# A change to a kernel

A Trainium2 kernel in raw Bass. Each change is traced through the code before it is run; then its result is given, and at the end why.

## The inputs

The reference program's inputs, by name, type and shape:

~~~text
x: float32 [16, 1024, 512]
ctx_1024: float32 [16, 64, 512]
fside_Bx16_0: float32 [16, 16]
L0_xattn_ln1_w: float32 [512]
L0_xattn_ln1_b: float32 [512]
L0_xattn_ln2_w: float32 [512]
L0_xattn_ln2_b: float32 [512]
L0_xattn_Wq: float32 [512, 1024]
L0_xattn_Wkv: float32 [512, 2048]
L0_xattn_Wout: float32 [1024, 512]
L0_ffn_weight: float32 [512, 512]
L0_ffn_aux_weight1: float32 [512, 512]
L0_ffn_aux_weight2: float32 [512, 512]
L0_ffn_bias: float32 [512]
~~~

## The kernel

This version passes the check below. Parts that the changes do not touch are left out, as marked.

~~~python
from contextlib import ExitStack
import numpy as np
import concourse.bass as bass
from concourse import mybir
F32 = mybir.dt.float32
F32R = mybir.dt.float32r
ALU = mybir.AluOpType
ACT = mybir.ActivationFunctionType
AX_XY = mybir.AxisListType.XY
P = 128
BANK = 512
EPS = 1e-5
B, ROWS, D = 16, 1024, 512
CTX, H, DH = 64, 16, 64
INNER = H * DH
PAIRS = H // 2
DC = D // P
TPB = ROWS // P
T = B * TPB
RING = 8
SCALE = DH ** -0.5
assert DH == CTX == P // 2 and D == BANK and INNER == 2 * BANK and TPB == 8 == RING
# ... lines 23 to 28 stand in the diff
    xT_t = x_turned
    out_t = out.rearrange("b (n p) d -> (b n) p d", p=P)
    with ExitStack() as ctx:
        def sb(name, cols, dt=F32):
            return ctx.enter_context(nc.sbuf_tensor(name, [P, cols], dt))
        def sem(name):
            return ctx.enter_context(nc.semaphore(name))
        M_hi, M_lo = sb("M_hi", DC * INNER, F32R), sb("M_lo", DC * INNER, F32R)
        N_hi, N_lo = sb("N_hi", PAIRS * D, F32R), sb("N_lo", PAIRS * D, F32R)
# ... lines 38 to 55 stand in the diff
        var1, var2 = sb("var1", 1), sb("var2", 1)
        rs1, rs2 = sb("rs1", 1), sb("rs2", 1)
# ... lines 58 to 69 stand in the diff
        stage = [take(2 * D) for _ in range(3)]
        ctx_in = [take(D) for _ in range(3)]
# ... lines 72 to 92 stand in the diff
        def passes(eng, ps, pairs, wait_lo=None, last=True):
            n = 0
            for sh, _, mh, ml in pairs:
                for mv in (mh, ml):
                    mm = eng.matmul(ps, sh, mv, start=(n == 0), stop=False)
                    n += 1
            if wait_lo:
                wait_lo()
            for k, (_, sl, mh, _) in enumerate(pairs):
                mm = eng.matmul(ps, sl, mh, start=False, stop=(k == len(pairs) - 1))
            return mm
        RING_W = 5
        stage = stage + [stage_more[:, i * 2 * D:(i + 1) * 2 * D] for i in range(2)]
        wk_v = wkv.rearrange("(k p) (s n) -> s k p n", p=P, s=2)
        pairs_of = lambda w: w.rearrange("(g k p) n -> g p k n", p=P, k=2)
        A1, A2, W = pairs_of(aux1T), pairs_of(aux2), pairs_of(ffn_wT)
        WQ, WO = pairs_of(wqT), pairs_of(wout)
        chunks = []
# ... lines 111 to 119 stand in the diff
        CHUNKS = len(chunks)
        turn_bank, prod_ps = banks[0:4], banks[4:8]
        CTX_TILES = B * CTX // P
        pe_steps = [("mix", 0), ("mix", 1), ("turn", 0), ("w3", 0), ("w3", 1), ("turn", 1),
                    ("w3", 2), ("turn", 2), ("w3", 3), ("turn", 3)]
        steps = [("split", 0), ("split", 1), ("stats", 0), ("norm", 0), ("split", 2), ("split", 3),
                 ("center", 4), ("center", 5), ("split", 4), ("a12", 0), ("a12", 1), ("split", 5),
                 ("a12", 2), ("a12", 3), ("turn", 0), ("load", 3), ("stats", 1), ("norm", 1), ("split", 6),
# ... lines 128 to 145 stand in the diff
        CENTERED = {c: n for n, c in enumerate((4, 5, *range(WQ_FIRST, WQ_FIRST + 4)))}
        s_wbn, s_wag, s_wc = sem("s_wbn"), sem("s_wag"), sem("s_wc")
        s_bq, s_fold, s_fac = sem("s_bq"), sem("s_fold"), sem("s_fac")
        s_shi, s_slo = sem("s_shi"), sem("s_slo")
        s_cbn, s_cag, s_cv, s_crs, s_cz, s_czw, s_czb = (sem(n) for n in (
# ... lines 151 to 156 stand in the diff
                cut = lambda y: y.rearrange("p (k r) -> p k r", k=DC)
                return [cut(y[:, :])[:, :, i * P:(i + 1) * P] for y in (N_hi, N_lo)] + [cut(turn_bank[i % 4][:])]
            hi, lo, col = (Wq_hi, Wq_lo, 2048) if step == "a12" else (W3_hi, W3_lo, 0)
            return [y[:, col + i * D:col + (i + 1) * D] for y in (hi, lo)] + [prod_ps[i][:]]
        sems_of = {"a12": s_a12, "w3": s_w3, "turn": s_turn}
        ctx_t = ctx_rows.rearrange("(n p) d -> n p d", p=P)
        def setup_sp(sp):
# ... lines 164 to 168 left out
                sp.dma_start(dst, src).then_inc(s_stage[c % RING_W], 16)
            def load_row(row, dst, s):
# ... lines 171 to 176 stand in the diff
            load_chunk(2)
# ... lines 178 to 183 left out
            for step, i in steps:
# ... lines 185 to 191 left out
                if step == "w3" and i == 0:
# ... lines 193 to 195 left out
                    sp.dma_start(fs, fs_cols).then_inc(s_rows, 16)
                if step == "kv":
                    which, half, p = kv_where(i)
# ... lines 199 to 219 stand in the diff
            pool.memset(eps2[:], EPS).then_inc(s_const, 1)
            pool.wait_ge(s_const, 3)
            for step, i in steps:
# ... lines 223 to 226 left out
                if step == "norm":
# ... lines 228 to 231 left out
                    pool.tensor_tensor(z, z, ln1_w_row, ALU.mult).then_inc(s_czw, 1)
                    pool.wait_ge(s_czw, i + 1)
                    pool.tensor_tensor(z, z, ln1_b_row, ALU.add).then_inc(s_czb, 1)
                if step == "center":
                    n = CENTERED[i]
                    pool.wait_ge(s_wag, 2 * n + 2)
# ... lines 238 to 250 stand in the diff
                    if i in CENTERED:
                        act.wait_ge(s_wc, CENTERED[i] + 1)
                    else:
                        act.wait_ge(s_stage[i % RING_W], 16 * (i // RING_W + 1))
# ... lines 255 to 283 stand in the diff
                    dve.wait_ge(s_ctx[i % 3], 16 * (i // 3 + 1))
                    dve.bn_stats(bn1, ctx_in[i % 3]).then_inc(s_cbn, 1)
# ... lines 286 to 288 left out
                    dve.tensor_scalar(var1[:], mv1[:, 1:2], EPS, None, ALU.add).then_inc(s_cv, 1)
# ... lines 290 to 293 left out
                if step == "split":
                    _, hi, lo, col, _ = chunks[i]
# ... lines 296 to 319 left out
                if step == "center":
                    dve.wait_ge(s_stage[i % RING_W], 16 * (i // RING_W + 1))
                    if i >= WQ_FIRST:
                        dve.wait_ge(s_fold, i - WQ_FIRST + 1)
                    at_least(dve, s_wc, CENTERED[i] - 1)
                    for k in range(2):
                        n = 2 * CENTERED[i] + k
                        at_least(dve, s_wag, n)
                        dve.bn_stats(bn_w, stage[i % RING_W][:, k * D:(k + 1) * D]).then_inc(s_wbn, 1)
# ... lines 329 to 344 stand in the diff
                    ks = (2 * i, 2 * i + 1)
                    st = lambda y, k: y[:, k * D + m * P:k * D + (m + 1) * P]
                    mo = lambda y, k: y[:, k * D:(k + 1) * D]
# ... lines 348 to 351 left out
                    pe.wait_ge(s_slo, 2 * i + 2)
                    for m in range(4):
                        for k in ks:
                            pe.matmul(prod_ps[m][:], st(M_hi, k), mo(Wq_lo, k), start=False, stop=False)
                            mm = pe.matmul(prod_ps[m][:], st(M_lo, k), mo(Wq_hi, k), start=False, stop=(k == 3))
                        if i == 1:
                            mm.then_inc(s_a12[0], 1)
                if step == "w3":
# ... lines 360 to 363 left out
                    mo = lambda y, k: y[:, 2048 + k * D:2048 + (k + 1) * D]
                    passes(pe, prod_ps[i][:], [(st(M_hi, k), st(M_lo, k), mo(Wq_hi, k), mo(Wq_lo, k))
                                               for k in range(DC)]).then_inc(s_w3[0], 1)
                if step == "turn":
# ... lines 368 to 371 left out
                    for k in range(DC):
                        tr = pe.transpose(turn_bank[i % 4][:, k * P:(k + 1) * P], ctx_in[i % 3][:, k * P:(k + 1) * P], ident)
                    tr.then_inc(s_turn[0], 1)
# ... lines 375 to 394 stand in the diff
        s_kin, s_vin = sem("s_kin"), sem("s_vin")
# ... lines 396 to 402 stand in the diff
        s_sum, s_inv, s_p = two("s_sum"), two("s_inv"), two("s_p")
        s_pw, s_pr = two("s_pw"), two("s_pr")
        s_pt, s_pTh, s_pTl = two("s_pt"), two("s_pTh"), two("s_pTl")
# ... lines 406 to 434 stand in the diff
            src = kv_scratch[which].rearrange("q p b j -> b p q j")[bass.ds(b, 1)].rearrange("o p q j -> (o p) q j")
            sp.dma_start(kvf.rearrange("p (q j) -> p q j", j=CTX), src).then_inc(s, 16)
        def load_k(sp, b):
            at_least(sp, s_vp, b)
            load_kv(sp, 0, b, s_kin)
# ... lines 440 to 473 stand in the diff
        def m_ps(c, s):
            return fold_ps[c % 4][:].rearrange("p (i s a j) -> p i s a j", i=2, s=2, j=J2)[:, :, s]
        def m_part(y, c, dt=F32R):
            dc, g = m_where(c)
            cols = half_of(y[:, dc * INNER:(dc + 1) * INNER].bitcast(dt), g // 2)
            return cols.rearrange("p (a k j) -> p k a j", a=4, j=J2)[:, 2 * (g % 2):2 * (g % 2) + 2]
        def m_bank_read(pe, b8, c):
            if c % 2:
                pe.wait_ge(s_mlv, b8 + c // 2 + 1)
# ... lines 483 to 485 left out
        def fold_m_pe(pe, b8, cs, free=lambda c: None):
            for c in cs:
                if c == 0:
                    pe.wait_ge(s_kp, b8 // 8 + 1)
                if c < 4:
                    free(c)
                else:
                    m_bank_read(pe, b8, c - 4)
                dc, g = m_where(c)
                for i in range(2):
# ... lines 496 to 509 stand in the diff
                if c % 2 == 0:
                    k = c // 2
                    if k >= 2:
                        act.wait_ge(s_mlg, b8 + k - 1)
                    act.copy(in_pairs(m_cross[k % 2]), m_ps(c, 1)).then_inc(s_mq, 1)
                act.copy(m_part(M_hi, c), m_ps(c, 0)).then_inc(s_mh, 1)
        def m_dve(dve, b8, cs):
# ... lines 517 to 524 stand in the diff
                dve.tensor_tensor(rest, m_ps(c, 0), m_part(M_hi, c, F32), ALU.subtract).then_inc(s_mr, 1)
                if c % 2:
                    dve.wait_ge(s_mr, 2 * b8 + c + 1)
                    dve.tensor_tensor(m_part(M_lo, c), m_ps(c, 1), rest, ALU.add).then_inc(s_mlv, 1)
        def m_pool(pool, b8, ks):
            for k in ks:
                pool.wait_ge(s_mr, 2 * b8 + 2 * k + 1)
                pool.wait_ge(s_mq, b8 + k + 1)
                pool.tensor_tensor(m_part(M_lo, 2 * k), in_pairs(m_rest_g[k % 2]), in_pairs(m_cross[k % 2]),
                                   ALU.add).then_inc(s_mlg, 1)
        def fold_n_pe(pe, b8, ps, free):
            pe.wait_ge(s_vp, b8 // 8 + 1)
            for p in ps:
                if p < 4:
                    free(p)
# ... lines 540 to 546 stand in the diff
                act.copy(dst(c), fold_ps[c % 4][:]).then_inc(done, 1)
        def fold_lo(dve, b8, cs, produced, done, hi, lo):
# ... lines 549 to 562 stand in the diff
            act.activation(junk_ps[:], src, ACT.Identity, accum_out=st[:, 0:1]).then_inc(s_sum, 1)
            act.wait_ge(s_sum, u + 1)
            act.activation(st[:, 1:2], st[:, 0:1], ACT.Identity, scale=-1.0 / D).then_inc(s_mean, 1)
            act.wait_ge(s_mean, u + 1)
            act.activation(junk_ps[:], src, ACT.Square, bias=st[:, 1:2], accum_out=st[:, 2:3]).then_inc(s_sq, 1)
            act.wait_ge(s_sq, u + 1)
            at_least(act, s_rs, u)
            act.activation(var[:], st[:, 2:3], ACT.Identity, bias=eps[:], scale=mul / D).then_inc(s_var, 1)
# ... lines 571 to 573 left out
        def pow1(pool, u):
# ... lines 575 to 588 stand in the diff
                        attn=not known or 1 <= t <= T, x2=not known or 2 <= t <= T + 1, ffn=not known or t >= 3,
                        fold_m=m == 7 and (not known or t + 1 < T), fold_n=m == 0 and (not known or t < T),
                        more=not known or t + TPB < T)
        def ended(t, m):
            return not isinstance(t, int) or t >= 3
        def slot_sp(sp, t, m):
            has = parts(t, m)
            fetch = not isinstance(t, int) or t + 2 < T
# ... lines 597 to 604 stand in the diff
                load_v(sp, (t + 3) // 8)
            if has["x2"]:
                sp.wait_ge(s_x2w, 16 * (t - 1))
                for a in range(4):
                    src = x2_scratch[m % 2].rearrange("(g r) (a c) -> a r g c", g=4, a=4)[a]
                    dst = x2_moved[a * J2:(a + 1) * J2, :].rearrange("p (g c) -> p g c", g=4)
                    sp.dma_start(dst, src).then_inc(s_x2r, 16)
            if has["scores"]:
# ... lines 613 to 618 stand in the diff
                    for a in range(4):
                        src = p_scratch[m % 2].rearrange("(g r) (q a c) -> q a r g c", g=4, q=2, a=4)[q, a]
                        dst = half_of(p_moved, q)[a * J2:(a + 1) * J2, :].rearrange("p (g c) -> p g c", g=4)
                        sp.dma_start(dst, src).then_inc(s_pr[q], 16)
            if has["ffn"]:
                sp.wait_ge(s_y, t - 2)
                r = (m - 3) % RING
                sp.dma_start(out_t[bass.ds(t - 3, 1), :, :].rearrange("o p d -> (o p) d"), xr[r]).then_inc(s_xout[r], 16)
            if fetch:
                load_x(sp, t + 2, (m + 2) % RING)
        def slot_pe(pe, t, m):
            has = parts(t, m)
            first = isinstance(t, int) and t == 0
            if has["scores"]:
                pe.wait_ge(s_xTh, t + 1)
                for q in range(2):
# ... lines 635 to 642 left out
                    st = lambda y, k: y[:, k * P:(k + 1) * P]
                    passes(pe, S_ps[q][:], [(st(xT_hi, k), st(xT_lo, k), mo(M_hi, k), mo(M_lo, k)) for k in range(DC)],
                           (lambda: pe.wait_ge(s_xTl, t + 1)) if q == 0 else None).then_inc(s_sc[q], 1)
            def chain():
                pe.wait_ge(s_x2Th, t - 2)
                at_least(pe, s_fb, t - 3)
                st = lambda y, k: y[:, k * P:(k + 1) * P]
                mo = lambda y, k: y[:, k * D:(k + 1) * D]
                def before_lo():
                    if has["fold_m"]:
                        fold_m_pe(pe, t + 1, (0, 1), lambda c: pe.wait_ge(s_sb[c], t + 1))
# ... lines 654 to 662 stand in the diff
                at_least(pe, s_x2, t - 1)
                if m == 1:
                    pe.wait_ge(s_nl, t + 7)
            if first:
                fold_n_pe(pe, t, range(4), lambda c: pe.wait_ge(s_sb[c], t + 1) if c < 2 else None)
            folds = ((2, 3, 4), (5, 6, 7), (8, 9, 10, 11), (12, 13, 14, 15))
            for q in range(2):
# ... lines 670 to 677 stand in the diff
                        for mv in (N_hi, N_lo):
                            pe.matmul(O_ps[:], pT_hi[:, k * P:(k + 1) * P], n_cols(mv, k),
# ... lines 680 to 682 left out
                if has["attn"]:
                    pe.wait_ge(s_pTl[q], t)
                    for k in ks:
                        mm = pe.matmul(O_ps[:], pT_lo[:, k * P:(k + 1) * P], n_cols(N_hi, k), start=False, stop=(k == 7))
# ... lines 687 to 690 left out
        def slot_act(act, t, m):
# ... lines 692 to 701 left out
            if has["ffn"]:
                act.wait_ge(s_x2t, t - 2)
                at_least(act, s_f, t - 3)
                act.copy(x2T_hi[:], turned[:]).then_inc(s_x2Th, 1)
            if has["x2"]:
                act.wait_ge(s_x2, t - 1)
                layernorm_stats(act, xr[(m - 2) % RING], st2, var2, eps2, s_xsum2, s_mean2, s_sq2, s_var2, s_rs2, t - 2, 1.0)
            if has["scores"]:
                exp(0)
# ... lines 711 to 732 stand in the diff
                act.wait_ge(s_fb, t - 2)
                act.activation(hid, hid, ACT.Tanh).then_inc(s_th, 1)
# ... lines 735 to 738 left out
        def slot_dve(dve, t, m):
            has = parts(t, m)
            first = isinstance(t, int) and t == 0
            r2 = (m - 2) % RING
# ... lines 743 to 749 stand in the diff
                                         in1=half_of(bias, q), op0=ALU.mult, op1=ALU.add).then_inc(s_sb[q], 1)
            def maximum(q):
                dve.wait_ge(s_sb[q], t + 1)
                dve.tensor_reduce(row_max[m % 2][:, q * H2:(q + 1) * H2], heads(half_of(S[m % 2], q)), AX_XY,
                                  ALU.max).then_inc(s_mx[q], 1)
            def inverse_sums(q):
                hs = slice(q * H2, (q + 1) * H2)
                dve.wait_ge(s_ex[q], t + 1)
                dve.tensor_reduce(row_sum[m % 2][:, hs], heads(half_of(S[m % 2], q)), AX_XY, ALU.add).then_inc(s_sum[q], 1)
# ... lines 759 to 816 left out
            if ended(t, m):
# ... lines 818 to 820 left out
                dve.scalar_tensor_tensor(out=hid, in0=F_ps[:], scalar=rs2[:, 0:1], in1=ffn_bias_row[:],
# ... lines 822 to 831 stand in the diff
                fold_lo(dve, t, range(8), *N_fold)
        def slot_pool(pool, t, m):
            has = parts(t, m)
            def subtract_maximum(q):
                pool.wait_ge(s_mx[q], t + 1)
                for h in range(2):
                    s = half_of(S[m % 2], q)[:, h * 256:(h + 1) * 256].rearrange("p (s k j) -> p s k j", s=2, j=J2)
                    row = row_max[m % 2][:, q * H2 + 4 * h:q * H2 + 4 * h + 4].unsqueeze(1).unsqueeze(3)
                    last = pool.tensor_tensor(s, s, row.to_broadcast([P, 2, 4, J2]), ALU.subtract)
                last.then_inc(s_sub[q], 1)
            def normalise(q):
# ... lines 843 to 845 left out
                pool.tensor_tensor(s, s, inv, ALU.mult).then_inc(s_p[q], 1)
# ... lines 847 to 853 left out
                normalise(1)
# ... lines 855 to 861 stand in the diff
                at_least(pool, s_fb, t - 2)
# ... lines 863 to 865 left out
            if ended(t, m):
                pool.wait_ge(s_th, t - 2)
# ... lines 868 to 877 stand in the diff
            with eng.Fori(0, B - 1) as b:
# ... lines 879 to 882 left out
        with nc.Block() as block:
            @block.sync
            def _(sp):
# ... lines 886 to 889 left out
            @block.tensor
# ... lines 891 to 915 stand in the diff
                setup_pool(pool)
# ... lines 917 to 948 left out
~~~

## The check

Each version is built for the chip and then run in the instruction-level simulator with its race detector on. The run must end, and the outputs must be finite and agree with the reference within bounds. A version can fail by a data race, a semaphore race, a deadlock, NaN or inf, wrong values, a read of memory that it has not written, or a refusal by the build. The simulator fills memory that was never written with NaN and refuses most reads of bytes that still belong to an earlier tile. The race detector takes semaphore waits and drains, with what follows from them, as order. Queue order serves between TensorE's matmuls and transposes, except in the row-tile case below; on another engine it does not order a compute instruction's write after an earlier compute instruction's read, whatever the distance. It also counts as data races, when nothing orders them, two engines on one PSUM bank and 32-partition quadrant, reads included; two matmuls from different row tiles of one tiling mode into one bank and quadrant; and two Pool instructions in which different Q7 cores both read or both write the same 16 partitions, the cores being counted from each operand's start partition. A wait on an engine's compute instruction covers its earlier compute instructions. Most reads of SBUF or PSUM bytes last written under another tensor's name are refused, padding included.

## Change 1, to the kernel above

~~~diff
--- before.py
+++ after.py
@@ -23,6 +23,7 @@
 def build(nc, x, x_turned, ctx_rows, fs_cols, ln1_w, ln1_b, ln2_w, ln2_b, wqT, wkv, wout, ffn_wT, aux1T, aux2,
           ffn_bias, ident_in, out):
     p_scratch = nc.dram_tensor("p_scratch", (2, P, INNER), F32, kind="Internal").ap()
+    bias_scratch = nc.dram_tensor("bias_scratch", (B, INNER), F32, kind="Internal").ap()
     x2_scratch = nc.dram_tensor("x2_scratch", (2, P, D), F32, kind="Internal").ap()
     kv_scratch = nc.dram_tensor("kv_scratch", (2, PAIRS, P, B, CTX), F32, kind="Internal").ap()
     x_t = x.rearrange("b (n p) d -> (b n) p d", p=P)
@@ -38,18 +39,14 @@
         Wq_hi, Wq_lo = sb("Wq_hi", PAIRS * D, F32R), sb("Wq_lo", PAIRS * D, F32R)
         Wo_hi, Wo_lo = sb("Wo_hi", PAIRS * D, F32R), sb("Wo_lo", PAIRS * D, F32R)
         W3_hi, W3_lo = sb("W3_hi", DC * D, F32R), sb("W3_lo", DC * D, F32R)
-        bd = sb("bd", PAIRS * 2 * P, F32R)
-        ku_hi, ku_lo = sb("ku_hi", PAIRS * CTX, F32R), sb("ku_lo", PAIRS * CTX, F32R)
+        bdk, bdv = sb("bdk", PAIRS * 2 * P, F32R), sb("bdv", PAIRS * 2 * P, F32R)
         xT_hi, xT_lo = sb("xT_hi", D, F32R), sb("xT_lo", D, F32R)
         x2T_hi, x2T_lo = sb("x2T_hi", D, F32R), sb("x2T_lo", D, F32R)
         with nc.sbuf_tensor("stage_more", [P, 4 * D], F32) as stage_more:
             pass
         pT_hi, pT_lo = sb("pT_hi", INNER, F32R), sb("pT_lo", INNER, F32R)
         p_moved, x2_moved, turned = sb("p_moved", INNER), sb("x2_moved", D), sb("turned", D)
-        half_ones = [sb(f"half_ones{i}", P, F32R) for i in range(2)]
         ffn_bias_row = sb("ffn_bias_row", D)
-        F_fac = sb("F_fac", B * PAIRS)
-        U_fac = sb("U_fac", B * PAIRS)
         minus_half = sb("minus_half", 1)
         st1, st2 = sb("st1", 3), sb("st2", 3)
         eps1, eps2 = sb("eps1", 1), sb("eps2", 1)
@@ -58,12 +55,12 @@
         row_max = [sb(f"row_max{i}", H) for i in range(2)]
         row_sum = [sb(f"row_sum{i}", H) for i in range(2)]
         row_inv = [sb(f"row_inv{i}", 2 * H) for i in range(2)]
-        area = sb("area", 19 * D)
+        area = sb("area", 18 * D)
         def carve():
             at = [0]
             def take(cols):
                 at[0] += cols
-                assert at[0] <= 19 * D
+                assert at[0] <= 18 * D
                 return area[:, at[0] - cols:at[0]]
             return take
         take = carve()
@@ -72,21 +69,24 @@
         kv_out = [take(D) for _ in range(2)]
         ln1_w_row, ln1_b_row, ln2_w_row, ln2_b_row = (take(D) for _ in range(4))
         ident, fs, bq, bn1, bn_w, mv1, mv_w = (take(n) for n in (P, B * PAIRS, PAIRS, 6, 6, 2, 8))
+        F_fac, U_fac = take(B * PAIRS), take(B * PAIRS)
+        ku, bias_out = ctx_in[0:2], ln2_b_row
+        head_ones = bdv[:, 0:P]
+        ku_hi, ku_lo = (x2T_hi, x2T_lo), (xT_hi, xT_lo)
         take = carve()
         xr = [take(D) for _ in range(4)]
         S = [take(INNER) for _ in range(2)]
-        xT = [take(D) for _ in range(2)]
-        hid = take(D)
+        xT, hid = take(D), take(D)
         bias = take(INNER)
-        kvf, kus = take(PAIRS * CTX), take(PAIRS * CTX)
+        kvf, m_rest = take(PAIRS * CTX), take(PAIRS * CTX)
         xr = xr + [take(D) for _ in range(RING - 4)]
         m_rest_v, m_cross, m_rest_g = ([y[:, i * 2 * P:(i + 1) * 2 * P] for i in range(2)]
-                                       for y in (kus, S[0][:, 0:BANK], S[0][:, BANK:INNER]))
+                                       for y in (m_rest, S[0][:, 0:BANK], S[0][:, BANK:INNER]))
         banks = [ctx.enter_context(nc.psum_tensor(f"bank{i}", [P, BANK], F32)) for i in range(8)]
         S_ps = banks[0:2]
-        spare_ps, junk_ps, O_ps, F_ps = banks[4:8]
+        junk_ps, O_ps, F_ps = banks[5:8]
         fold_ps = banks[0:4]
-        bias_ps = (O_ps, spare_ps)
+        kb_ps = banks[0:2]
         def at_least(eng, s, n):
             if not isinstance(n, int) or n > 0:
                 eng.wait_ge(s, n)
@@ -111,9 +111,9 @@
         for g in range(2):
             chunks += [(A1[g], M_hi, M_lo, g * 1024, None), (A2[g], Wq_hi, Wq_lo, g * 1024, None)]
         chunks += [(W[g], M_hi, M_lo, 2048 + g * 1024, None) for g in range(2)]
-        chunks += [(wk_v[0, k], Wo_hi, Wo_lo, k * 1024, None) for k in range(4)]
-        WV_FIRST = len(chunks)
-        chunks += [(wk_v[1, k], M_hi, M_lo, k * 1024, "w3") for k in range(4)]
+        chunks += [(wk_v[1, k], Wo_hi, Wo_lo, k * 1024, None) for k in range(4)]
+        WK_FIRST = len(chunks)
+        chunks += [(wk_v[0, k], M_hi, M_lo, k * 1024, "w3") for k in range(4)]
         WQ_FIRST = len(chunks)
         chunks += [(WQ[g], Wq_hi, Wq_lo, g * 1024, "w3") for g in range(4)]
         chunks += [(WO[g], Wo_hi, Wo_lo, g * 1024, "k") for g in range(4)]
@@ -128,18 +128,20 @@
                  ("stats", 2), ("norm", 2), ("w3", 0), ("split", 7), ("w3", 1), ("turn", 1), ("load", 4),
                  ("stats", 3), ("norm", 3), ("split", 8), ("w3", 2), ("turn", 2), ("load", 5), ("split", 9),
                  ("w3", 3), ("turn", 3), ("load", 6), ("stats", 4), ("norm", 4)]
-        beside = {0: [("split", 10), ("stats", 5), ("norm", 5)], 1: [("split", 11)],
-                  2: [("turn", 4), ("load", 7), ("stats", 6), ("norm", 6)], 3: [("split", 12)],
-                  4: [("turn", 5), ("stats", 7), ("norm", 7)], 5: [("split", 13)], 6: [("turn", 6)], 8: [("turn", 7)],
-                  18: [("factors", 0)], 21: [("k0", 0)], 29: [("x0", 0)]}
+        beside = {0: [("split", 10), ("stats", 5), ("norm", 5)], 1: [("split", 11), ("load", 7), ("stats", 6), ("norm", 6)],
+                  2: [("turn", 4), ("stats", 7), ("norm", 7)], 3: [("split", 12)], 4: [("turn", 5)],
+                  5: [("turn", 6), ("split", 13)], 6: [("turn", 7)],
+                  15: [("factors", 0)], 24: [("k0_load", 0)], 28: [("k0", 0)], 29: [("x0", 0)]}
         for g in range(4):
             beside[(9, 10, 12, 14)[g]] = [("fold", g), ("center", WQ_FIRST + g)]
             beside[11 + 2 * g] = [("split", WQ_FIRST + g)]
-            beside[25 + g] = [("split", WQ_FIRST + 4 + g)]
+            beside[(20, 22, 25, 27)[g]] = [("split", WQ_FIRST + 4 + g)]
         for n in range(4 * PAIRS):
-            pe_steps += [("kv", n)] + ([("turn", 4 + n // 2)] if n in (1, 3, 5, 7) else [])
+            pe_steps += [("kv", n)] + ([("turn", {1: 4, 3: 5, 4: 6, 6: 7}[n])] if n in (1, 3, 4, 6) else [])
+            pe_steps += [("kb", n - 18)] if n >= 18 else []
             steps += [("kv", n)] + beside.get(n, [])
-        kv_where = lambda n: ((n // 8) % 2, n // 16, n % 8)
+        pe_steps += [("kb", 14), ("kb", 15)]
+        kv_where = lambda n: (1 - n // 16, (n // 8) % 2, n % 8)
         s_const, s_ones, s_ident, s_ln1, s_rows = (sem(n) for n in ("s_const", "s_ones", "s_ident", "s_ln1", "s_rows"))
         s_stage = [sem(f"s_stage{i}") for i in range(RING_W)]
         s_ctx = [sem(f"s_ctx{i}") for i in range(3)]
@@ -151,6 +153,7 @@
             "s_cbn", "s_cag", "s_cv", "s_crs", "s_cz", "s_czw", "s_czb"))
         s_a12, s_w3, s_turn = ([sem(f"{n}{w}") for w in ("", "_hi", "_lo")] for n in ("s_a12", "s_w3", "s_turn"))
         s_kv, s_kvo = sem("s_kv"), sem("s_kvo")
+        s_ku, s_kuh, s_kul, s_kb, s_kbo, s_kbst = (sem(n) for n in ("s_ku", "s_kuh", "s_kul", "s_kb", "s_kbo", "s_kbst"))
         s_kvst = [sem(f"s_kvst{i}") for i in range(2)]
         def evacuated(step, i):
             if step == "turn":
@@ -171,6 +174,13 @@
                 sp.dma_start(dst, row.rearrange("(a n) -> a n", a=1).to_broadcast([P, D])).then_inc(s, 16)
             def load_ctx(i):
                 sp.dma_start(ctx_in[i % 3], ctx_t[i]).then_inc(s_ctx[i % 3], 16)
+            def store_bias(k):
+                half, p = k // 8, k % 8
+                sp.wait_ge(s_kbo, k + 1)
+                for h in range(2):
+                    rows = bias_scratch[half * 8:half * 8 + 8].rearrange(
+                        "b (q h s k j) -> q k h b s j", q=2, h=2, s=2, k=4)[p // 4, p % 4, h:h + 1]
+                    sp.dma_start(rows, bias_out[h * DH:h * DH + 1, :].rearrange("o (b s j) -> o b s j", b=8, s=2)).then_inc(s_kbst, 16)
             load_chunk(0)
             load_chunk(1)
             load_ctx(0)
@@ -199,21 +209,24 @@
                     sp.wait_ge(s_kvo, i + 1)
                     sp.dma_start(kv_scratch[which, p, :, half * 8:half * 8 + 8, :],
                                  kv_out[i % 2].rearrange("p (b j) -> p b j", b=8)).then_inc(s_kvst[i % 2], 16)
-                if step == "k0":
+                if step == "kv" and i >= 18:
+                    store_bias(i - 18)
+                if step == "k0_load":
                     for q in s_kvst:
-                        sp.wait_ge(q, 16 * 4)
-                    sp.wait_ge(s_fold, 4)
+                        sp.wait_ge(q, 16 * 12)
                     load_k(sp, 0)
                 if step == "x0":
                     sp.wait_ge(s_slo, CHUNKS)
                     load_x(sp, 0, 0)
                     load_x(sp, 1, 1)
-                    sp.wait_ge(s_bq, 2 * 4)
-                    load_xT(sp, 0, 0)
+            load_v(sp, 0)
+            sp.wait_ge(s_kb, 2 * PAIRS)
+            load_xT(sp, 0)
+            store_bias(14)
+            store_bias(15)
             for q in s_kvst:
                 sp.wait_ge(q, 16 * 16)
-            load_xT(sp, 1, 1)
-            load_v(sp, 0)
+            load_bias(sp, 0)
         def setup_pool(pool):
             pool.memset(minus_half[:], -0.5).then_inc(s_const, 1)
             pool.memset(eps1[:], EPS * EPS).then_inc(s_const, 1)
@@ -238,13 +251,16 @@
                     rows = stage[i % RING_W].rearrange("p (k d) -> p k d", k=2)
                     means = mv_w.rearrange("p (i k s) -> p i k s", i=2, k=2)[:, n % 2, :, 0:1].to_broadcast([P, 2, D])
                     pool.tensor_tensor(rows, rows, means, ALU.subtract).then_inc(s_wc, 1)
-                if step == "k0":
-                    pool.wait_ge(s_fac, 3)
-                    k_prepare_pool(pool, 0)
-                    ku_split_lo(pool, 0)
-                if step == "x0":
-                    pow1(pool, 0)
+                if step == "kv" and i >= 16:
+                    k = i - 16
+                    pool.wait_ge(s_kuh, k + 1)
+                    pool.tensor_tensor(ku_lo[k % 2][:], ku[k % 2], ku_hi[k % 2][:].bitcast(F32), ALU.subtract).then_inc(s_kul, 1)
+            pow1(pool, 0)
         def setup_act(act):
+            def bias_evacuate(k):
+                act.wait_ge(s_kb, k + 1)
+                at_least(act, s_kbst, 32 * k)
+                act.copy(bias_out, kb_ps[k % 2][:]).then_inc(s_kbo, 1)
             for step, i in steps:
                 if step == "split":
                     _, hi, _, col, gate = chunks[i]
@@ -255,29 +271,38 @@
                     if gate == "w3":
                         act.wait_ge(s_w3[0], 4)
                     if gate == "k":
-                        act.wait_ge(s_kv, 24)
+                        act.wait_ge(s_kv, 16)
                     act.copy(hi[:, col:col + 1024], stage[i % RING_W]).then_inc(s_shi, 1)
                 if step in sems_of:
                     made, to_hi, _ = sems_of[step]
                     hi, _, ps = evacuated(step, i)
                     act.wait_ge(made, i + 1)
                     act.copy(hi, ps).then_inc(to_hi, 1)
-                if step == "kv":
+                if step == "kv" and i < 16:
                     act.wait_ge(s_kv, i + 1)
                     at_least(act, s_kvst[i % 2], 16 * (i // 2))
                     act.copy(kv_out[i % 2], prod_ps[i % 4][:]).then_inc(s_kvo, 1)
+                if step == "kv" and i >= 16:
+                    k = i - 16
+                    act.wait_ge(s_ku, k + 1)
+                    at_least(act, s_kb, k - 1)
+                    act.copy(ku_hi[k % 2][:], ku[k % 2]).then_inc(s_kuh, 1)
+                    if k >= 2:
+                        bias_evacuate(k - 2)
                 if step == "k0":
                     k_prepare_act(act, 0)
                 if step == "x0":
                     act.wait_ge(s_const, 3)
                     ln1_stats(act, 0, 0)
+            bias_evacuate(14)
+            bias_evacuate(15)
         def setup_dve(dve):
+            for y in (bdk, bdv):
+                dve.memset(y[:].bitcast(F32), 0.0).then_inc(s_ones, 1)
+            dve.wait_ge(s_ones, 2)
             for half in range(2):
-                dve.memset(half_ones[half][:].bitcast(F32), 0.0).then_inc(s_ones, 1)
-            dve.memset(bd[:].bitcast(F32), 0.0).then_inc(s_ones, 1)
-            dve.wait_ge(s_ones, 3)
-            for half in range(2):
-                dve.memset(half_ones[half][half * DH:(half + 1) * DH, :].bitcast(F32), 1.0).then_inc(s_ones, 1)
+                own = slice(half * DH, (half + 1) * DH)
+                dve.memset(bdv[own, own].bitcast(F32), 1.0).then_inc(s_ones, 1)
             for step, i in steps:
                 if step == "stats":
                     at_least(dve, s_cz, i)
@@ -329,16 +354,32 @@
                         dve.wait_ge(s_wbn, n + 1)
                         dve.bn_aggr(mv_w[:, 2 * (n % 4):2 * (n % 4) + 2], bn_w).then_inc(s_wag, 1)
                 if step == "factors":
-                    dve.tensor_scalar(F_fac[:], fs, SCALE, SCALE, ALU.mult, ALU.add).then_inc(s_fac, 1)
+                    dve.tensor_scalar(F_fac, fs, SCALE, SCALE, ALU.mult, ALU.add).then_inc(s_fac, 1)
                     dve.wait_ge(s_fac, 1)
-                    v = lambda a: a[:].rearrange("p (b q) -> p b q", q=PAIRS)
+                    v = lambda a: a.rearrange("p (b q) -> p b q", q=PAIRS)
                     dve.tensor_tensor(v(U_fac), v(F_fac), bq.unsqueeze(1).to_broadcast([P, B, PAIRS]),
                                       ALU.mult).then_inc(s_fac, 1)
                     dve.wait_ge(s_fac, 2)
-                    dve.scalar_tensor_tensor(out=U_fac[:], in0=fs, scalar=SCALE, in1=U_fac[:],
+                    dve.scalar_tensor_tensor(out=U_fac, in0=fs, scalar=SCALE, in1=U_fac,
                                              op0=ALU.mult, op1=ALU.add).then_inc(s_fac, 1)
+                if step == "kv" and i >= 16:
+                    k = i - 16
+                    half, p = k // 8, k % 8
+                    if k == 0:
+                        dve.wait_ge(s_fac, 3)
+                        dve.wait_ge(s_turn[0], CTX_TILES)
+                    by_batch = lambda a: a.rearrange("p (b j) -> p b j", b=8)
+                    of_head = lambda a: a.rearrange("p (b q) -> p q b", q=PAIRS)[:, p, half * 8:half * 8 + 8].unsqueeze(
+                        2).to_broadcast([P, 8, CTX])
+                    dve.wait_ge(s_kv, i + 1)
+                    dve.wait_ge(s_kvo, i)
+                    at_least(dve, s_kul, k - 1)
+                    dve.tensor_tensor(by_batch(ku[k % 2]), by_batch(prod_ps[i % 4][:]), of_head(U_fac), ALU.mult).then_inc(s_ku, 1)
+                    dve.wait_ge(s_kvst[i % 2], 16 * (i // 2))
+                    dve.tensor_tensor(by_batch(kv_out[i % 2]), by_batch(prod_ps[i % 4][:]), of_head(F_fac),
+                                      ALU.mult).then_inc(s_kvo, 1)
                 if step == "k0":
-                    diag_lo(dve, s_kh, s_kp, 0)
+                    diag_lo(dve, bdk, s_kh, s_kp, 0)
         def setup_pe(pe):
             for step, i in pe_steps:
                 if step == "mix":
@@ -375,20 +416,26 @@
                 if step == "kv":
                     which, half, p = kv_where(i)
                     if i == 0:
-                        pe.wait_ge(s_slo, WV_FIRST)
-                    if i == 8:
+                        pe.wait_ge(s_slo, WK_FIRST)
+                    if i == 16:
                         pe.wait_ge(s_slo, WQ_FIRST)
-                    if i in (0, 16):
+                    if i in (0, 8):
                         pe.wait_ge(s_turn[2], 4 + 4 * half)
                     if i < 4:
                         pe.wait_ge(s_w3[2], i + 1)
                     else:
                         pe.wait_ge(s_kvo, i - 3)
-                    w = (M_hi, M_lo) if which else (Wo_hi, Wo_lo)
+                    w = (Wo_hi, Wo_lo) if which else (M_hi, M_lo)
                     st = lambda y, k: y[:, k * INNER + p * P:k * INNER + (p + 1) * P]
                     mo = lambda y, k: y[:, k * 1024 + half * BANK:k * 1024 + (half + 1) * BANK]
                     passes(pe, prod_ps[i % 4][:], [(st(w[0], k), st(w[1], k), mo(N_hi, k), mo(N_lo, k))
                                                    for k in range(DC)]).then_inc(s_kv, 1)
+                if step == "kb":
+                    pe.wait_ge(s_ones, 4)
+                    pe.wait_ge(s_kul, i + 1)
+                    at_least(pe, s_kbo, i - 1)
+                    pe.matmul(kb_ps[i % 2][:], head_ones, ku_hi[i % 2][:], start=True, stop=False)
+                    pe.matmul(kb_ps[i % 2][:], head_ones, ku_lo[i % 2][:], start=False, stop=True).then_inc(s_kb, 1)
         two = lambda name: [sem(f"{name}{i}") for i in range(2)]
         s_xin = [sem(f"s_xin{i}") for i in range(RING)]
         s_xout = [sem(f"s_xout{i}") for i in range(RING)]
@@ -396,7 +443,7 @@
         s_xsum1, s_mean1, s_sq1, s_var1, s_rs1 = (sem(n) for n in ("s_xsum1", "s_mean1", "s_sq1", "s_var1", "s_rs1"))
         s_xsum2, s_mean2, s_sq2, s_var2, s_rs2 = (sem(n) for n in ("s_xsum2", "s_mean2", "s_sq2", "s_var2", "s_rs2"))
         s_x2w, s_x2r, s_x2t = sem("s_x2w"), sem("s_x2r"), sem("s_x2t")
-        s_xT = two("s_xT")
+        s_xT = sem("s_xT")
         s_xTh, s_xTl = sem("s_xTh"), sem("s_xTl")
         s_x2Th, s_x2Tl = sem("s_x2Th"), sem("s_x2Tl")
         s_sc, s_sb, s_mx, s_sub, s_ex = two("s_sc"), two("s_sb"), two("s_mx"), two("s_sub"), two("s_ex")
@@ -406,29 +453,31 @@
         s_o, s_x2, s_f, s_fb, s_th, s_y = (sem(n) for n in ("s_o", "s_x2", "s_f", "s_fb", "s_th", "s_y"))
         s_m, s_mh, s_mr, s_mq, s_mlg, s_mlv = (sem(n) for n in ("s_m", "s_mh", "s_mr", "s_mq", "s_mlg", "s_mlv"))
         s_n, s_nh, s_nl = sem("s_n"), sem("s_nh"), sem("s_nl")
-        s_bi, s_bs = two("s_bi"), sem("s_bs")
-        s_ku, s_ks, s_kuh, s_kh, s_kp = (sem(n) for n in ("s_ku", "s_ks", "s_kuh", "s_kh", "s_kp"))
-        s_kul = sem("s_kul")
+        s_bin = sem("s_bin")
+        s_kh, s_kp = sem("s_kh"), sem("s_kp")
         s_vh, s_vp = sem("s_vh"), sem("s_vp")
         J2 = CTX // 2
         heads = lambda a: a.rearrange("p (h s k j) -> p h k s j", h=2, s=2, j=J2)
         half_of = lambda a, q: a[:, q * BANK:(q + 1) * BANK]
         H2 = H // 2
-        def diag(part, half):
+        def diag(bd, part, half):
             blocks = bd[half * DH:(half + 1) * DH, :].rearrange("p (q c) -> p q c", c=2 * P)
             return blocks[:, :, part * P + half * CTX:part * P + (half + 1) * CTX]
-        def bd_cols(p, part, n=1):
+        def bd_cols(bd, p, part, n=1):
             return bd[:, (2 * p + part) * P:(2 * p + part + n) * P]
         def dense(y, half):
             return y[half * DH:(half + 1) * DH, :].rearrange("p (q j) -> p q j", j=CTX)
-        def of_batch(y, b):
-            return y[:, bass.ds(b * PAIRS, PAIRS)].unsqueeze(2).to_broadcast([P, PAIRS, CTX])
         def load_x(sp, u, r):
             at_least(sp, s_xout[r], 2 * (u - r) if not isinstance(u, int) else 16 * (u // RING))
             sp.dma_start(xr[r], x_t[bass.ds(u, 1), :, :].rearrange("o p d -> (o p) d")).then_inc(s_xin[r], 16)
-        def load_xT(sp, u, r):
-            at_least(sp, s_xTl, u - 1)
-            sp.dma_start(xT[r], xT_t[bass.ds(u, 1), :, :].rearrange("o p c -> (o p) c")).then_inc(s_xT[r], 16)
+        def load_xT(sp, u):
+            at_least(sp, s_xTl, u)
+            sp.dma_start(xT, xT_t[bass.ds(u, 1), :, :].rearrange("o p c -> (o p) c")).then_inc(s_xT, 16)
+        def load_bias(sp, b):
+            at_least(sp, s_sb[1], 8 * b)
+            if isinstance(b, int) and b == 0:
+                sp.wait_ge(s_kbst, 32 * 16)
+            sp.dma_start(bias, bias_scratch[bass.ds(b, 1), :].to_broadcast([P, INNER])).then_inc(s_bin, 16)
         def x_loaded(eng, u, r):
             eng.wait_ge(s_xin[r], 2 * (u - r) + 16)
         def load_kv(sp, which, b, s):
@@ -440,34 +489,26 @@
         def load_v(sp, b):
             sp.wait_ge(s_kp, b + 1)
             load_kv(sp, 1, b, s_vin)
-        def k_prepare_pool(pool, b):
-            pool.wait_ge(s_kin, 16 * b + 16)
-            q = lambda a: a.rearrange("p (q j) -> p q j", j=CTX)
-            pool.tensor_tensor(q(kus), q(kvf), of_batch(U_fac, b), ALU.mult).then_inc(s_ku, 1)
-            pool.wait_ge(s_ku, b + 1)
-            pool.tensor_tensor(q(kvf), q(kvf), of_batch(F_fac, b), ALU.mult).then_inc(s_ks, 1)
-        def ku_split_lo(pool, b):
-            pool.wait_ge(s_kuh, b + 1)
-            pool.tensor_tensor(ku_lo[:], kus, ku_hi[:].bitcast(F32), ALU.subtract).then_inc(s_kul, 1)
-        def diag_lo(dve, s_hi, s_done, b):
+        def diag_lo(dve, bd, s_hi, s_done, b):
             dve.wait_ge(s_hi, b + 1)
             for half in range(2):
-                last = dve.tensor_tensor(diag(1, half), dense(kvf, half), diag(0, half).bitcast(F32), ALU.subtract)
+                last = dve.tensor_tensor(diag(bd, 1, half), dense(kvf, half), diag(bd, 0, half).bitcast(F32), ALU.subtract)
             last.then_inc(s_done, 1)
         def k_prepare_act(act, b):
-            at_least(act, s_bi[1], b)
-            act.wait_ge(s_ku, b + 1)
-            act.copy(ku_hi[:], kus).then_inc(s_kuh, 1)
-            at_least(act, s_n, 8 * b)
-            act.wait_ge(s_ks, b + 1)
+            act.wait_ge(s_kin, 16 * b + 16)
+            at_least(act, s_m, 16 * b)
+            if isinstance(b, int):
+                act.wait_ge(s_ones, 4)
             for half in range(2):
-                last = act.copy(diag(0, half), dense(kvf, half))
+                last = act.copy(diag(bdk, 0, half), dense(kvf, half))
             last.then_inc(s_kh, 1)
         def v_prepare_act(act, b):
             act.wait_ge(s_vin, 16 * b + 16)
-            act.wait_ge(s_m, 16 * b + 16)
+            if isinstance(b, int):
+                act.wait_ge(s_kb, 2 * PAIRS)
+            at_least(act, s_n, 8 * b)
             for half in range(2):
-                last = act.copy(diag(0, half), dense(kvf, half))
+                last = act.copy(diag(bdv, 0, half), dense(kvf, half))
             last.then_inc(s_vh, 1)
         m_where = lambda c: ((c // 2) % 4, 2 * (c // 8) + c % 2)
         in_pairs = lambda a: a.rearrange("p (i a j) -> p i a j", i=2, j=J2)
@@ -496,14 +537,9 @@
                     p = 2 * g + i
                     st = lambda y: y[:, p * D + dc * P:p * D + (dc + 1) * P]
                     ps = fold_ps[c % 4][:, i * 2 * P:(i + 1) * 2 * P]
-                    pe.matmul(ps, st(Wq_hi), bd_cols(p, 0, 2), start=True, stop=False)
-                    mm = pe.matmul(ps[:, 0:P], st(Wq_lo), bd_cols(p, 0), start=False, stop=True)
+                    pe.matmul(ps, st(Wq_hi), bd_cols(bdk, p, 0, 2), start=True, stop=False)
+                    mm = pe.matmul(ps[:, 0:P], st(Wq_lo), bd_cols(bdk, p, 0), start=False, stop=True)
                 mm.then_inc(s_m, 1)
-        def bias_pe(pe, b8):
-            pe.wait_ge(s_kul, b8 // 8 + 1)
-            for half in range(2):
-                pe.matmul(bias_ps[half][:], half_ones[half][:], ku_hi[:], start=True, stop=False)
-                pe.matmul(bias_ps[half][:], half_ones[half][:], ku_lo[:], start=False, stop=True).then_inc(s_bi[half], 1)
         def m_act(act, b8, cs):
             for c in cs:
                 act.wait_ge(s_m, 2 * b8 + c + 1)
@@ -517,8 +553,6 @@
             for c in cs:
                 k = c // 2
                 rest = in_pairs((m_rest_v if c % 2 else m_rest_g)[k % 2])
-                if c == 1:
-                    dve.wait_ge(s_kul, b8 // 8 + 1)
                 if k >= 2:
                     dve.wait_ge(s_mlv if c % 2 else s_mlg, b8 + k - 1)
                 dve.wait_ge(s_mh, 2 * b8 + c + 1)
@@ -540,7 +574,7 @@
                 else:
                     pe.wait_ge(s_nl, b8 + p - 3)
                 mo = lambda y: y[:, p * D:(p + 1) * D]
-                passes(pe, fold_ps[p % 4][:], [(bd_cols(p, 0), bd_cols(p, 1), mo(Wo_hi), mo(Wo_lo))]).then_inc(s_n, 1)
+                passes(pe, fold_ps[p % 4][:], [(bd_cols(bdv, p, 0), bd_cols(bdv, p, 1), mo(Wo_hi), mo(Wo_lo))]).then_inc(s_n, 1)
         def fold_hi(act, b8, cs, produced, done, dst):
             for c in cs:
                 act.wait_ge(produced, b8 + c + 1)
@@ -549,14 +583,6 @@
             for c in cs:
                 dve.wait_ge(produced, b8 + c + 1)
                 dve.tensor_tensor(lo(c), fold_ps[c % 4][:], hi(c).bitcast(F32), ALU.subtract).then_inc(done, 1)
-        def bias_copy(act, b8):
-            for half in range(2):
-                act.wait_ge(s_bi[half], b8 // 8 + 1)
-                for q in range(2):
-                    cols = half_of(bias, q).rearrange("p (h s k j) -> p h k s j", h=2, s=2, j=J2)[:, half]
-                    made = bias_ps[half][:].rearrange("p (q k s j) -> p q k s j", q=2, s=2, j=J2)[:, q]
-                    last = act.copy(cols, made)
-            last.then_inc(s_bs, 1)
         n_cols = lambda y, c: y[:, c * D:(c + 1) * D]
         N_fold = (s_nh, s_nl, lambda c: n_cols(N_hi, c), lambda c: n_cols(N_lo, c))
         def layernorm_stats(act, src, st, var, eps, s_sum, s_mean, s_sq, s_var, s_rs, u, mul):
@@ -575,14 +601,14 @@
             pool.wait_ge(s_var1, u + 1)
             at_least(pool, s_sb[1], u)
             pool.tensor_tensor(rs1[:], var1[:], minus_half[:], ALU.pow).then_inc(s_rs1, 1)
-        def xT_split_hi(act, u, r):
-            act.wait_ge(s_xT[r], 8 * (u - r) + 16)
+        def xT_split_hi(act, u):
+            act.wait_ge(s_xT, 16 * u + 16)
             at_least(act, s_sc[1], u)
-            act.copy(xT_hi[:], xT[r]).then_inc(s_xTh, 1)
-        def xT_split_lo(eng, u, r):
+            act.copy(xT_hi[:], xT).then_inc(s_xTh, 1)
+        def xT_split_lo(eng, u):
             eng.wait_ge(s_xTh, u + 1)
             at_least(eng, s_sc[1], u)
-            eng.tensor_tensor(xT_lo[:], xT[r], xT_hi[:].bitcast(F32), ALU.subtract).then_inc(s_xTl, 1)
+            eng.tensor_tensor(xT_lo[:], xT, xT_hi[:].bitcast(F32), ALU.subtract).then_inc(s_xTl, 1)
         def parts(t, m):
             known = isinstance(t, int)
             return dict(scores=not known or t < T, following=not known or t + 1 < T,
@@ -597,8 +623,8 @@
             if has["x2"]:
                 sp.wait_ge(s_x2, t - 1)
                 sp.dma_start(x2_scratch[m % 2], xr[(m - 2) % RING]).then_inc(s_x2w, 16)
-            if fetch:
-                load_xT(sp, t + 2, m % 2)
+            if has["more"] and m == 7:
+                load_bias(sp, (t + 1) // 8)
             if has["more"] and m == 3:
                 load_k(sp, (t + 5) // 8)
             if has["more"] and m == 5:
@@ -613,6 +639,10 @@
                 for q in range(2):
                     sp.wait_ge(s_p[q], t + 1)
                     sp.dma_start(p_scratch[m % 2][:, q * BANK:(q + 1) * BANK], half_of(S[m % 2], q)).then_inc(s_pw[q], 16)
+                if isinstance(t, int) and t == 0:
+                    load_xT(sp, 1)
+                if fetch:
+                    load_xT(sp, t + 2)
                 for q in range(2):
                     sp.wait_ge(s_pw[q], 16 * t + 16)
                     at_least(sp, s_pt[q], t)
@@ -654,9 +684,6 @@
                     pe.wait_ge(s_x2Tl, t - 2)
                 passes(pe, F_ps[:], [(st(x2T_hi, k), st(x2T_lo, k), mo(W3_hi, k), mo(W3_lo, k)) for k in range(DC)],
                        before_lo).then_inc(s_f, 1)
-            if has["fold_m"]:
-                pe.wait_ge(s_x2, t - 1)
-                bias_pe(pe, t + 1)
             if has["ffn"]:
                 chain()
             if has["attn"]:
@@ -670,8 +697,6 @@
                 ks = range(4 * q, 4 * q + 4)
                 if has["fold_m"]:
                     fold_m_pe(pe, t + 1, folds[2 * q])
-                    if q == 0:
-                        pe.wait_ge(s_bs, (t + 1) // 8 + 1)
                 if has["attn"]:
                     pe.wait_ge(s_pTh[q], t)
                     for k in ks:
@@ -711,22 +736,21 @@
             if has["attn"]:
                 pT_hi_part(0)
             if has["following"]:
-                xT_split_hi(act, t + 1, (m + 1) % 2)
+                xT_split_hi(act, t + 1)
             if first:
                 fold_hi(act, t, range(6), s_n, s_nh, N_fold[2])
             if has["scores"]:
                 exp(1)
             if has["fold_m"]:
                 m_act(act, t + 1, range(2))
-                bias_copy(act, t + 1)
             if has["attn"]:
                 pT_hi_part(1)
             if has["following"]:
                 ln1_stats(act, t + 1, (m + 1) % RING)
-            if has["fold_n"] and not first:
-                v_prepare_act(act, t // 8)
             if has["more"] and m == 4:
                 k_prepare_act(act, (t + 4) // 8)
+            if has["more"] and m == 6:
+                v_prepare_act(act, (t + 2) // 8)
             if has["fold_m"]:
                 m_act(act, t + 1, range(2, 10))
             if ended(t, m):
@@ -743,7 +767,7 @@
             def read_scores(q):
                 dve.wait_ge(s_sc[q], t + 1)
                 if m == 0 and q == 0:
-                    dve.wait_ge(s_bs, t // 8 + 1)
+                    dve.wait_ge(s_bin, 2 * t + 16)
                     dve.wait_ge(s_mlg, t + 8)
                 dve.wait_ge(s_rs1, t + 1)
                 dve.scalar_tensor_tensor(out=half_of(S[m % 2], q), in0=S_ps[q][:], scalar=rs1[:, 0:1],
@@ -822,10 +846,10 @@
                                          op0=ALU.mult, op1=ALU.add).then_inc(s_fb, 1)
             if has["fold_m"]:
                 m_dve(dve, t + 1, range(4, 6))
-            if has["fold_n"] and not first:
-                diag_lo(dve, s_vh, s_vp, t // 8)
             if has["more"] and m == 4:
-                diag_lo(dve, s_kh, s_kp, (t + 4) // 8)
+                diag_lo(dve, bdk, s_kh, s_kp, (t + 4) // 8)
+            if has["more"] and m == 6:
+                diag_lo(dve, bdv, s_vh, s_vp, (t + 2) // 8)
             if has["fold_m"]:
                 m_dve(dve, t + 1, range(6, 16))
             if has["fold_n"] and not first:
@@ -855,7 +879,7 @@
             if has["fold_m"]:
                 m_pool(pool, t + 1, range(1, 3))
             if has["following"]:
-                xT_split_lo(pool, t + 1, (m + 1) % 2)
+                xT_split_lo(pool, t + 1)
                 pow1(pool, t + 1)
             if has["x2"]:
                 pool.wait_ge(s_var2, t - 1)
@@ -868,10 +892,6 @@
                 pool.tensor_tensor(xr[(m - 3) % RING], xr[(m - 3) % RING], hid, ALU.add).then_inc(s_y, 1)
             if has["fold_m"]:
                 m_pool(pool, t + 1, range(5, 8))
-            if has["more"] and m == 3:
-                k_prepare_pool(pool, (t + 5) // 8)
-            if has["more"] and m == 4:
-                ku_split_lo(pool, (t + 4) // 8)
         def run(eng, slot):
             for t in range(3):
                 slot(eng, t, t)
@@ -891,25 +911,25 @@
             def _(pe):
                 setup_pe(pe)
                 pe.wait_ge(s_slo, CHUNKS)
+                pe.wait_ge(s_kbo, 2 * PAIRS)
                 fold_m_pe(pe, 0, range(16))
                 pe.wait_ge(s_kvo, 4 * PAIRS)
-                bias_pe(pe, 0)
                 run(pe, slot_pe)
             @block.scalar
             def _(act):
                 setup_act(act)
                 m_act(act, 0, range(8))
-                xT_split_hi(act, 0, 0)
+                xT_split_hi(act, 0)
                 m_act(act, 0, range(8, 16))
-                bias_copy(act, 0)
                 v_prepare_act(act, 0)
                 run(act, slot_act)
             @block.vector
             def _(dve):
                 setup_dve(dve)
                 m_dve(dve, 0, range(16))
-                xT_split_lo(dve, 0, 0)
-                diag_lo(dve, s_vh, s_vp, 0)
+                xT_split_lo(dve, 0)
+                diag_lo(dve, bdv, s_vh, s_vp, 0)
+                dve.wait_ge(s_kul, 2 * PAIRS)
                 run(dve, slot_dve)
             @block.gpsimd
             def _(pool):
~~~

### Trace

1. Diff in order.
- New DRAM `bias_scratch`.
- `bd` becomes `bdk` and `bdv`; the `half_ones`, `ku_hi/lo` and factor tensors go.
- `area` goes from 19 D to 18 D.
- The setup carve gains `F_fac, U_fac` and the aliases `ku`, `bias_out`, `head_ones`, `ku_hi`, `ku_lo`. The main carve has one `xT` and `m_rest`.
- `kb_ps` replaces `bias_ps`.
- The V and K chunks swap; `beside`, `pe_steps` and `kv_where` are redone.
- New semaphores `s_kb s_kbo s_kbst s_bin`; `s_ku s_kuh s_kul` are now declared with the setup's; `s_xT` becomes single.
- SP gains `store_bias`, `load_bias`, `k0_load`. Pool splits ku low, ACT evacuates bias, DVE scales K at evacuation, PE gains `kb`.
- Slots: `load_xT` moves, `bias_pe`/`bias_copy`/`k_prepare_pool` go, V is prepared at m == 6.

2. Space. Main carve: 4+4+1+1+2+1+1+4 = 18 D, exactly the assert. Setup carve: 6+3+2+4 = 15 D = 7680 columns, plus 128+128+8+6+6+2+8 = 286, plus 256, gives 8222, below 9216. Neither assert fires. `area` shrinks by 2 KiB per partition, and `bd` doubling costs 8 KiB. Against that go `ku_hi/lo` (4 KiB), `half_ones` (1 KiB) and the two factor tensors (1 KiB). The sum is unchanged: 8 added, 2+4+1+1 removed.

3. Are the new bias operands laid out right? `bdv[own, own]` set to 1 makes `bdv[:, 0:P]` block diagonal, so row `h * DH` of `kb_ps` holds the sum over head half h. The DMA source `[1, 512]` becomes (b 8, s 2, j 32). The destination is at q*512 + h*256 + s*128 + k*32 + j, which is the position that the removed `bias_copy` wrote. The layout agrees.

4. `s_ones`: two memsets, a wait for 2, then two more make 4. PE and ACT wait for 4, which is reachable.

5. K and V order. `kv_where(n)` is (1 - n//16, (n//8)%2, n%8): n=0 gives V, half 0, pair 0; n=15 gives V, half 1, pair 7; n=16 gives K, half 0, pair 0; n=31 gives K, half 1, pair 7. V weights are chunks 6 to 9 in `Wo`, and `WK_FIRST` = 10. K weights are 10 to 13 in `M`, and `WQ_FIRST` = 14. PE waits for 10 at i=0 and 14 at i=16. Gate "k" waits `s_kv` 16, after the last read of `Wo` as V weights. These match.

6. Can `k0_load`'s wait of 192 be met by the wrong stores? SP has issued store 24 on `s_kvst[0]` by then. But the write of `kv_out[0]` for 24 is behind `dve.wait_ge(s_kvst[i % 2], 16 * (i // 2))` = 192, so stores 0 to 22 had all landed before store 24 was issued. `s_kvst[1]` has only the stores up to 23. That question closes there.

7. Turns. PE does turns 4, 5, 6, 7 after kv 1, 3, 4, 6; the evacuators do them after kv 2, 4, 5, 6. Load 7 at key 1 reuses `ctx_in[1]` and needs turn 4, which PE reaches directly after kv 1. `("norm", 7)` is at key 2, before PE needs it after kv 6. There is no cycle up to kv 15.

8. The ku ring. DVE writes `ku[k % 2]` after `s_kul` ≥ k-1; ACT writes `ku_hi[k % 2]` after `s_kb` ≥ k-1; Pool writes `ku_lo` after `s_kuh` ≥ k+1, which follows that same PE wait. For k=0 `ctx_in[0]` is freed by `dve.wait_ge(s_turn[0], CTX_TILES)`; for k=2 the waits are 1 and 1; for k=15 they are 14 and 14. The reuse is ordered, provided that DVE gets past its first waits.

9. Those first waits, at k=0, begin with `dve.wait_ge(s_fac, 3)`. Who increments `s_fac`? The printed increments are the three in `if step == "factors":`, giving 1, 2, 3. So a `("factors", 0)` entry must stand in `steps` before `("kv", 16)`. The literal for `beside` has `15: [("factors", 0)]`, which would come after kv 15, early enough.

10. Does key 15 survive? The loop under the literal assigns, it does not append.
- g=0: `beside[9]` = fold 0, center 14; `beside[11]` = split 14; `beside[20]` = split 18.
- g=1: `beside[10]`, `beside[13]` = split 15, `beside[22]`.
- g=2: `beside[12]`, then `beside[11 + 2 * g]` is `beside[15]` = `[("split", 16)]`, then `beside[25]`.
- g=3: `beside[14]`, `beside[17]`, `beside[27]`.

At g=2 the list holding `("factors", 0)` is replaced. The old key 18 was outside 9 to 14, 11/13/15/17 and 25 to 28, so the old text had no such collision. Keys 24, 28 and 29 survive in the new one. The opening `steps` list, printed in full between the kernel text and the hunk, has no `factors` entry.

11. Following it forward. `steps` runs ... `("kv", 15), ("split", 16), ("kv", 16)`. DVE executes no factors block, so `s_fac` stays 0. At i=16 DVE stops on `s_fac` ≥ 3. PE computes kv 16, 17, 18 and 19 (kv 19 needs `s_kvo` ≥ 16, which ACT supplied) and then stops before kv 20 at `s_kvo` ≥ 17, or already at `("kb", 0)` after kv 18, on `s_kul` ≥ 1. ACT stops at `s_ku` ≥ 1, Pool at `s_kuh` ≥ 1, SP at `s_kvo` ≥ 17. Each of these goes back to DVE, which is held by a semaphore that nothing raises. Omitted lines might hold another increment of `s_fac`, but the old wait for 3 matched the three printed ones.

12. Remaining places. `load_xT(sp, 0)` follows `s_kb` ≥ 16, so the `xT_hi/lo` aliases are free. `v_prepare_act` waits `s_kb` 16 before overwriting `head_ones`. `load_bias` for b=0 waits `s_kbst` 512 = 16 × 32. The readers of `ln2_b_row`, now also `bias_out`, are in left-out lines and stay open; its first new write is after kv 18, past the stop anyway.

13. Weighing. Nothing found in the space, operands or names would refuse the build, and no race shows before kv 16. The lost `factors` entry is certain on every schedule, since it comes from the Python dictionary and not from timing. The forecast is a hang in setup, with DVE waiting on `s_fac` at kv 16.

Verdict before the run: it deadlocks (chance of passing: 3 in 100).

### Result

The version deadlocked.

~~~text
DeadlockException: Deadlock detected!
simulate(): machine quiescent with 47 timeline(s) still parked — deadlock:
  core 0 I-1245: parked on SemWait { wait: SyncWait { sync_type: semaphore, id: 141, ant_name: Some("s_kul"), wait_mode: sem_ge_imm, wait_value: Some(1), wait_reg: None }, receive_overhead_ns: 29 }
  core 0 I-144: parked on SemWait { wait: SyncWait { sync_type: semaphore, id: 138, ant_name: Some("s_kvo"), wait_mode: sem_ge_imm, wait_value: Some(17), wait_reg: None }, receive_overhead_ns: 0 }
  core 0 I-3076: parked on SemWait { wait: SyncWait { sync_type: semaphore, id: 139, ant_name: Some("s_ku"), wait_mode: sem_ge_imm, wait_value: Some(1),
~~~

## Trying a fix

Step 10 found it: `s_kul` ≥ 1, `s_kvo` ≥ 17 and the cut `s_ku` line all wait on DVE, held at `s_fac`. Keep both entries under key 15. Hidden behind: slot 0's `load_xT(sp, 1)` awaits `s_p[1]`, but ACT's `xT_split_hi` precedes `exp(1)`; load before the slots.

~~~diff
--- before.py
+++ after.py
@@ -135,5 +135,5 @@
         for g in range(4):
             beside[(9, 10, 12, 14)[g]] = [("fold", g), ("center", WQ_FIRST + g)]
-            beside[11 + 2 * g] = [("split", WQ_FIRST + g)]
+            beside[11 + 2 * g] = [("split", WQ_FIRST + g)] + beside.get(11 + 2 * g, [])
             beside[(20, 22, 25, 27)[g]] = [("split", WQ_FIRST + 4 + g)]
         for n in range(4 * PAIRS):
@@ -228,4 +228,5 @@
                 sp.wait_ge(q, 16 * 16)
             load_bias(sp, 0)
+            load_xT(sp, 1)
         def setup_pool(pool):
             pool.memset(minus_half[:], -0.5).then_inc(s_const, 1)
@@ -640,6 +641,4 @@
                     sp.wait_ge(s_p[q], t + 1)
                     sp.dma_start(p_scratch[m % 2][:, q * BANK:(q + 1) * BANK], half_of(S[m % 2], q)).then_inc(s_pw[q], 16)
-                if isinstance(t, int) and t == 0:
-                    load_xT(sp, 1)
                 if fetch:
                     load_xT(sp, t + 2)
~~~

The factors now run after fold 3 and before kv 16, so `s_fac` reaches 3. The moved load waits for `s_xTl` ≥ 1, which DVE raises before its slots without needing SP's slots, and the `s_xT` counts stay the same. No space changes. The remaining risk is a race or hang after kv 16, which the first run never reached, especially through left-out waits on `bq`, `fs` and the x2 path. Chance of passing: 77 in 100.

The patched version passed the check.

The pass bears out the lost factors step, and the patch cures it without loosening a wait; the patched version was not run on a chip. The moved load was not tested alone. Its path from `exp(1)` to `s_p[1]` rests partly on left-out lines. SP now waits for `s_xTl` ≥ 1 before its slots. Slot 0, ahead of the `s_p` waits, would also serve for `load_xT(sp, 1)`.

## Why change 1 failed

The deciding rule comes from the code: a dictionary assignment replaces the list, and a wait needs an increment that is issued. The second fault, a circle of waits, falls under the second half of that rule. Before the change, setup loaded tile 1 into a second `xT` buffer, ahead of every slot. A chip would hang too, since the program holds a wait that nothing satisfies; the Trainium skill's page on debugging hangs names unsatisfiable semaphore waits as a cause.

The trace in hindsight. The forecast was right. The printed lines do not show DVE's own wait on `s_fac`; they show waits that lead back to it. Step 10 decided it, by running the loop's keys to `beside[15]`. Step 11 is false in one place: "PE computes kv 16, 17, 18 and 19". `pe_steps` puts `("kb", 0)` between kv 18 and kv 19, so PE stops there after kv 18, as the step's own alternative has it. Its stops for ACT and SP agree with the message. Its doubt about another `s_fac` increment in left-out lines is settled by the hang and the repair. Step 12 checked `load_xT(sp, 0)` but not `load_xT(sp, 1)`, and so missed the circle, which the patched version does not have. Step 12 left the readers of `ln2_b_row` open, on left-out lines; the patched version ran past that point and passed.

To carry over. When a schedule is a dictionary with literal keys and a loop assigns computed keys afterwards, list every computed key and look for one that replaces a literal entry. When a load moves behind a wait, follow that wait back to see whether it depends on a step queued after the load's own reader.
